# Self-ordering waits on ScalarE row sums and on the VectorE scale-maximum chain

A Trainium2 kernel in raw Bass, reviewed for correctness before it was run.

## The reference

~~~python
import numpy as np
import jax
import jax.numpy as jnp
def _softmax(x, axis=-1):
    return jax.nn.softmax(x, axis=axis)
def _gelu(x):
    return jax.nn.gelu(x, approximate=True)
def _silu(x):
    return jax.nn.silu(x)
def _sigmoid(x):
    return jax.nn.sigmoid(x)
def _layernorm(x, axis=-1, eps=1e-05):
    m = jnp.mean(x, axis=axis, keepdims=True)
    v = jnp.var(x, axis=axis, keepdims=True)
    return (x - m) / jnp.sqrt(v + eps)
def _scatter_add(tgt, idx, src, axis=0):
    return tgt.at[idx].add(src)
def _segment_sum(src, seg, n):
    return jax.ops.segment_sum(src, seg, n)
kernel_name = 'mk_xattn_ffn_d1_seqx_r4_eeae9d'
def setup_inputs(seed: int=0):
    np.random.seed(seed)
    _w = jnp.asarray
    def _rec_inputs():
        import jax
        import jax.numpy as jnp
        _rk = jax.random.key(seed)
        x = -0.000125 + 0.9999 * jax.random.normal(jax.random.fold_in(_rk, 1), (2, 512, 1024), jnp.float32)
        _lenS = 512 - jax.random.randint(jax.random.fold_in(_rk, 7), (2,), 0, max(1, 512 // 4) + 1, jnp.int32)
        _lenS2 = 1024 - jax.random.randint(jax.random.fold_in(_rk, 8), (2,), 0, max(1, 1024 // 4) + 1, jnp.int32)
        _ctx_4096P = jax.random.normal(jax.random.fold_in(_rk, 11), (2, 16, 1024), jnp.float32)
        _ctx_4096c = jax.random.dirichlet(jax.random.fold_in(_rk, 511), 0.3 * jnp.ones((16,), jnp.float32), (2, 1024))
        _ctx_4096t = jnp.einsum('bsk,bkd->bsd', _ctx_4096c, _ctx_4096P)
        _ctx_4096t = _ctx_4096t * jax.lax.rsqrt(jnp.mean(jnp.square(_ctx_4096t)) + 1e-12) * 0.953939
        ctx_4096 = -5.72187e-05 + 0.999849 * (_ctx_4096t + 0.3 * jax.random.normal(jax.random.fold_in(_rk, 611), (2, 1024, 1024), jnp.float32))
        return (x, ctx_4096)
    x, ctx_4096 = _rec_inputs()
    def _L0_xattn_setup():
        import jax, jax.numpy as jnp
        import numpy as np
        QMIN = 0.0
        QMAX = 255.0
        def fake_quant(x, scale, zp):
            s = scale.reshape(())
            z = zp.reshape(())
            q = jnp.clip(jnp.round(x / s + z), QMIN, QMAX)
            return (q - z) * s
        key = jax.random.key(seed)
        k1, k2 = jax.random.split(key)
        B, M, K, N = (4, 512, 1024, 1024)
        x1 = jax.random.normal(k1, (B, M, K), dtype=jnp.float32)
        x2 = jax.random.normal(k2, (B, K, N), dtype=jnp.float32)
        x1_scale = jnp.full((1,), 8.0 / 255.0, dtype=jnp.float32)
        x1_zp = jnp.full((1,), 128.0, dtype=jnp.float32)
        x2_scale = jnp.full((1,), 8.0 / 255.0, dtype=jnp.float32)
        x2_zp = jnp.full((1,), 128.0, dtype=jnp.float32)
        return {'x1': x1, 'x2': x2, 'x1_scale': x1_scale, 'x1_zp': x1_zp, 'x2_scale': x2_scale, 'x2_zp': x2_zp}
    _L0_xattn_all = _L0_xattn_setup()
    _L0_xattn_in = {k: v for k, v in _L0_xattn_all.items() if k in ('x1_scale', 'x1_zp', 'x2_scale', 'x2_zp')}
    del _L0_xattn_all
    def _L0_ffn_setup():
        import jax, jax.numpy as jnp
        import numpy as np
        GROUP = 64
        def dequant_q40(w, s, out_features, in_features):
            msb = w >> 4
            lsb = (w & 15 ^ 8) - 8
            g = jnp.concatenate([msb, lsb], axis=1).reshape(-1, GROUP)
            deq = g.astype(s.dtype) * s[:, None]
            return deq.reshape(out_features, in_features)
        key = jax.random.key(seed)
        ks = jax.random.split(key, 7)
        dim, hidden = (1024, 2752)
        B, S = (2, 512)
        def packed(k, din, dout):
            return jax.random.randint(k, (din * dout // GROUP // 2, GROUP), -128, 128, dtype=jnp.int32)
        def scales(k, din, dout):
            return (jax.random.uniform(k, (din * dout // GROUP,), dtype=jnp.float32) + 0.5) * 0.01
        x = jax.random.normal(ks[0], (B, S, dim), dtype=jnp.float32)
        w1 = packed(ks[1], dim, hidden)
        s1 = scales(ks[2], dim, hidden)
        w2 = packed(ks[3], hidden, dim)
        s2 = scales(ks[4], hidden, dim)
        w3 = packed(ks[5], dim, hidden)
        s3 = scales(ks[6], dim, hidden)
        return {'x': x, 'w1': w1, 's1': s1, 'w2': w2, 's2': s2, 'w3': w3, 's3': s3}
    _L0_ffn_all = _L0_ffn_setup()
    _L0_ffn_in = {k: v for k, v in _L0_ffn_all.items() if k in ('w1', 's1', 'w2', 's2', 'w3', 's3')}
    del _L0_ffn_all
    return {'x': x, 'ctx_4096': ctx_4096, 'L0_xattn_x1_scale': _L0_xattn_in['x1_scale'], 'L0_xattn_x1_zp': _L0_xattn_in['x1_zp'], 'L0_xattn_x2_scale': _L0_xattn_in['x2_scale'], 'L0_xattn_x2_zp': _L0_xattn_in['x2_zp'], 'L0_ffn_w1': _L0_ffn_in['w1'], 'L0_ffn_s1': _L0_ffn_in['s1'], 'L0_ffn_w2': _L0_ffn_in['w2'], 'L0_ffn_s2': _L0_ffn_in['s2'], 'L0_ffn_w3': _L0_ffn_in['w3'], 'L0_ffn_s3': _L0_ffn_in['s3']}
def reference(x, ctx_4096, L0_xattn_x1_scale, L0_xattn_x1_zp, L0_xattn_x2_scale, L0_xattn_x2_zp, L0_ffn_w1, L0_ffn_s1, L0_ffn_w2, L0_ffn_s2, L0_ffn_w3, L0_ffn_s3):
    import jax
    import jax.numpy as jnp
    def _L0_xattn_ref(x1, x2, x1_scale, x1_zp, x2_scale, x2_zp):
        import jax, jax.numpy as jnp
        import numpy as np
        QMIN = 0.0
        QMAX = 255.0
        def fake_quant(x, scale, zp):
            s = scale.reshape(())
            z = zp.reshape(())
            q = jnp.clip(jnp.round(x / s + z), QMIN, QMAX)
            return (q - z) * s
        q1 = fake_quant(x1, x1_scale, x1_zp)
        q2 = fake_quant(x2, x2_scale, x2_zp)
        return jnp.matmul(q1, q2)
    def _L0_ffn_ref(x, w1, s1, w2, s2, w3, s3):
        import jax, jax.numpy as jnp
        import numpy as np
        GROUP = 64
        def dequant_q40(w, s, out_features, in_features):
            msb = w >> 4
            lsb = (w & 15 ^ 8) - 8
            g = jnp.concatenate([msb, lsb], axis=1).reshape(-1, GROUP)
            deq = g.astype(s.dtype) * s[:, None]
            return deq.reshape(out_features, in_features)
        dim = x.shape[-1]
        hidden = w1.shape[0] * w1.shape[1] * 2 // dim
        W1 = dequant_q40(w1, s1, hidden, dim)
        W3 = dequant_q40(w3, s3, hidden, dim)
        W2 = dequant_q40(w2, s2, dim, hidden)
        a = jnp.einsum('bsd,hd->bsh', x, W1)
        b = jnp.einsum('bsd,hd->bsh', x, W3)
        h = jax.nn.silu(a) * b
        return jnp.einsum('bsh,dh->bsd', h, W2)
    x = x + _L0_xattn_ref(_layernorm(x, axis=-1), ctx_4096, L0_xattn_x1_scale, L0_xattn_x1_zp, L0_xattn_x2_scale, L0_xattn_x2_zp)
    x = x + _L0_ffn_ref(_layernorm(x, axis=-1), L0_ffn_w1, L0_ffn_s1, L0_ffn_w2, L0_ffn_s2, L0_ffn_w3, L0_ffn_s3)
    return x
_drawn_inputs = setup_inputs
def setup_inputs(seed=0):
    import zlib
    import numpy as np
    out = dict(_drawn_inputs(seed))
    spreads = {}
    factors = {}
    for name, (base, spread) in spreads.items():
        noise = np.random.default_rng([zlib.crc32(name.encode()), seed]).standard_normal(out[name].shape)
        drawn = base * np.exp(spread * noise) if base else spread * noise
        out[name] = jnp.asarray(drawn.astype(out[name].dtype))
    for name, factor in factors.items():
        out[name] = (out[name] * factor).astype(out[name].dtype)
    return out
~~~

## The kernel before

This version failed with a data race:

~~~text
RaceCondition: Single-core race (core 0)
WRITE(hT) without proper synchronization with prior op WRITE(hT) which is Activation instruction #7, but this WRITE is only synchronized with Activation instructions through #3.
Prior Instruction I-454 : ACT Activation wait:S[x_rounded]>=1 out=[dt.float16@hT_set+7168:[[8192, 128], [1, 1024]], dt.float32@rsum_set:[[8, 128], [1, 1]]] in=[dt.bfloat16@aq_set:[[2048, 128], [1, 1024]], 0, 1, 0] func=ActivationFunctionType.Identity  update:S[rsum_ok]++1
Current Instruction I-458 : ACT Activation wait:S[x_rounded]>=2 out=[dt.float16@hT_set+7168:[[8192, 128], [1, 1024]], dt.float32@rsum_set+1:[[8, 128], [1, 1]]] in=[dt.bfloat16@aq_set+1024:[[2048, 128], [1, 1024]], 0, 1, 0] func=ActivationFunctionType.Identity  update:S[rsum_ok]++1
~~~

~~~python
from contextlib import ExitStack
import concourse.bass as bass
from concourse import mybir
P = 128
Q = 32
NQ = P // Q
D = 1024
ROWS = 1024
NB = 2
TT = ROWS // P
TPB = TT // NB
HALF = 512
GROUP = 64
HID = 2752
NG = HID // GROUP
SLOTS = 11
PER_Q = 10
PAIRS = 5
KC = D // P
HB = HID // Q
UB = (D // 2) // Q
EPS = 1e-5
CENTER = 128.0
ROUND = float(2 ** 23)
X_SCALE = float(2 ** 10)
W_SCALE = float(2 ** 10)
H_SHIFT = 13
ALU = mybir.AluOpType
ACT = mybir.ActivationFunctionType
F32 = mybir.dt.float32
F16 = mybir.dt.float16
BF16 = mybir.dt.bfloat16
I32 = mybir.dt.int32
AX = mybir.AxisListType
RABS = bass.bass_isa.ReduceOp.absmax
def build(nc, x, ctx_in, s_x1, z_x1, s_x2, z_x2, w1, s1, w2, s2, w3, s3, out):
    x_rows = x.rearrange("b (t p) d -> p (b t) d", p=P)
    out_rows = out.rearrange("b (t p) d -> p (b t) d", p=P)
    ctx_rows = ctx_in.rearrange("b (k p) n -> p (b k) n", p=P)
    w13_rows = [w.rearrange("(h j) c -> h (j c)", j=8) for w in (w1, w3)]
    s13_rows = [s.rearrange("(b q g) -> q b g", q=Q, g=16) for s in (s1, s3)]
    w2_pairs = w2.rearrange("(b q i) c -> q b i c", q=Q, i=NG)
    s2_pairs = s2.rearrange("(b q g) -> q b g", q=Q, g=2 * NG)
    with ExitStack() as es:
        def sb(name, shape, dt):
            return es.enter_context(nc.sbuf_tensor(name, shape, dt))
        def sem(name):
            return es.enter_context(nc.semaphore(name))
        x2 = sb("x2", [P, TT, D], F32)
        xT = sb("xT", [P, 2, KC, ROWS], F16)
        w13T = sb("w13T", [P, 2, 2, 2, KC, 256], F16)
        w2T = sb("w2T", [P, 2, 2, 2, 2, HALF], F16)
        ctxq = w2T[:, :, :, :, :, :].rearrange("p a b c d n -> p (a b c d n)").bitcast(BF16) \
            .rearrange("p (k n) -> p k n", k=KC)
        hT = sb("hT", [P, 2, 2, 2, ROWS], F16)
        raw13 = sb("raw13", [P, 2, 2, NQ, 2, GROUP], I32)
        land = sb("land", [P, 4, D], F32)
        raw2 = land[:, 0:3, :].bitcast(I32)
        raw2e = raw2[:, 0, :].rearrange("p (b c) -> p b c", c=GROUP)
        raw2o = raw2[:, 1:3, :].rearrange("p t n -> p (t n)").rearrange("p (b i c) -> p b i c", i=2, c=GROUP)
        w4 = sb("w4", [P, 2, D], I32)
        wt = sb("wt", [P, 2, D], F32)
        hbuf = sb("hbuf", [P, 2, HALF], F32)
        vbuf = sb("vbuf", [P, 2, D], F32)
        aq = sb("aq", [P, 2, D], BF16)
        aT = sb("aT", [P, KC, HALF], BF16)
        ccol = sb("ccol", [P, 2, HALF], F32)
        s13n = hT[:, 0, 0, :, :].rearrange("p e n -> p (e n)").bitcast(F32)[:, 0:2 * HB * 4] \
            .rearrange("p (m b g) -> p m b g", m=2, g=4)
        s13 = sb("s13", [P, 2, SLOTS, 2, NQ, 4], F32)
        s2t = sb("s2t", [P, UB, 53], F32)
        s2l = sb("s2l", [P, UB, 44], F32)
        ident = sb("ident", [P, P], F32)
        identb = sb("identb", [P, P], BF16)
        ones = sb("ones", [P, P], BF16)
        cst = sb("cst", [P, 16], F32)
        stats = sb("stats", [P, TPB, 2, 6], F32)
        mv = sb("mv", [P, TPB, 2], F32)
        rst = sb("rst", [P, TPB], F32)
        lnA = sb("lnA", [P, NB, TPB], F32)
        lnB = sb("lnB", [P, NB, TPB], F32)
        ln2A = sb("ln2A", [P, NB, TPB], F32)
        rsum = sb("rsum", [P, NB, TPB], F32)
        rterm = sb("rterm", [P, NB, TPB], F32)
        smax = sb("smax", [P, 4], F32)
        gmax = sb("gmax", [P, 4], F32)
        sinv = sb("sinv", [P, 4], F32)
        sc = sb("sc", [P, 8], F32)
        ps = es.enter_context(nc.psum_tensor("ps", [P, 8, HALF], F32))
        S1, Z1, S2, Z2, R1, R2, D1, D2, S12, CS, CB, RS, TMP = range(13)
        def c(i):
            return cst[:, i:i + 1]
        CW1, CW3, CW2, SA, SH, SO = range(6)
        def k(i):
            return sc[:, i:i + 1]
        cst_in = sem("cst_in")
        x_in = [sem(f"x_in{t}") for t in range(TT)]
        ctx_in_s = [sem(f"ctx_in{r}") for r in range(4)]
        s13_in = sem("s13_in")
        s2_in = sem("s2_in")
        raw13_in = [sem("raw1_in"), sem("raw3_in")]
        raw2_in = sem("raw2_in")
        zeroed = sem("zeroed")
        consts = sem("consts")
        s13_sorted = sem("s13_sorted")
        vchain = sem("vchain")
        cst_ok = sem("cst_ok")
        smax_ok = sem("smax_ok")
        gmax_ok = sem("gmax_ok")
        sc_ok = sem("sc_ok")
        var_ok = sem("var_ok")
        std_ok = sem("std_ok")
        ln1_ok = sem("ln1_ok")
        x_scaled = sem("x_scaled")
        x_clamped = sem("x_clamped")
        x_rounded = sem("x_rounded")
        rsum_ok = sem("rsum_ok")
        rterm_ok = sem("rterm_ok")
        ctx_scaled = sem("ctx_scaled")
        ctx_clamped = sem("ctx_clamped")
        ctx_rounded = sem("ctx_rounded")
        aT_psum = sem("aT_psum")
        aT_ok = sem("aT_ok")
        s1_done = sem("s1_done")
        ccol_ok = sem("ccol_ok")
        s1_read = sem("s1_read")
        x2_ok = sem("x2_ok")
        xn_ok = sem("xn_ok")
        xT_psum = sem("xT_psum")
        xT_hi = sem("xT_hi")
        xT_lo = sem("xT_lo")
        unpacked = sem("unpacked")
        weighed = sem("weighed")
        turned = sem("turned")
        w_hi = sem("w_hi")
        w_lo = sem("w_lo")
        f1_done = sem("f1_done")
        silu_ok = sem("silu_ok")
        h_ok = sem("h_ok")
        h_hi = sem("h_hi")
        h_lo = sem("h_lo")
        f2_done = sem("f2_done")
        f2_added = sem("f2_added")
        out_done = sem("out_done")
        block = es.enter_context(nc.Block())
        def piece_up_odd(v):
            return 4 + 12 * v
        def piece_down(v):
            return 8 + 12 * v
        def piece_up_even(v):
            return 12 + 12 * v
        LAST_DOWN = 4 + 12 * PAIRS
        def s1_bank(h, o):
            return (5 * h + o) % 6
        @block.sync
        def _(sp):
            for i, a in enumerate((s_x1, z_x1, s_x2, z_x2)):
                sp.dma_start(cst[:, i:i + 1], a.partition_broadcast(P)).then_inc(cst_in, 16)
            def load_x(t):
                sp.dma_start(x2[:, t, :], x_rows[:, t, :]).then_inc(x_in[t], 16)
            def load_up(m, first):
                for aq_ in range(NQ):
                    for e in range(2):
                        lo, step, n = first
                        src = bass.AP(w13_rows[m].tensor, (lo + Q * e) * 512 + 128 * aq_,
                                      [[512, Q], [step * 512, n], [1, 128]])
                        sp.dma_start(raw13[Q * aq_:Q * aq_ + Q, m, e, 0:n, :, :].rearrange("p a j c -> p a (j c)"),
                                     src).then_inc(raw13_in[m], 16)
            def load_down(v):
                for a in range(NQ):
                    p0 = Q * a
                    even = bass.AP(w2.tensor, (5 * a + v) * GROUP, [[NG * GROUP, Q], [Q * NG * GROUP, UB], [1, GROUP]])
                    odd = bass.AP(w2.tensor, (5 * a + 21 + v) * GROUP,
                                  [[NG * GROUP, Q], [Q * NG * GROUP, UB], [1, 2 * GROUP]])
                    sp.dma_start(raw2e[p0:p0 + Q], even).then_inc(raw2_in, 16)
                    sp.dma_start(raw2o[p0:p0 + Q].rearrange("p b i c -> p b (i c)"), odd).then_inc(raw2_in, 16)
            def load_ctx(n):
                if n >= 4:
                    sp.wait_ge(ctx_rounded, n - 3)
                sp.dma_start(land[:, n % 4, :], ctx_rows[:, n, :]).then_inc(ctx_in_s[n % 4], 16)
            for t in range(TPB):
                load_x(t)
            for n in range(4):
                load_ctx(n)
            load_up(0, (0, PER_Q * GROUP, NQ))
            load_up(1, (0, PER_Q * GROUP, NQ))
            for m in range(2):
                for a in range(NQ):
                    sp.dma_start(s13n[Q * a:Q * a + Q, m, :, :], s13_rows[m][:, :, 4 * a:4 * a + 4]).then_inc(s13_in, 16)
            for a in range(NQ):
                sp.dma_start(s2t[Q * a:Q * a + Q, :, :], s2_pairs[:, :, PER_Q * a:PER_Q * a + 53]).then_inc(s2_in, 16)
            for a in range(3):
                sp.dma_start(s2l[Q * a:Q * a + Q, :, :], s2_pairs[:, :, 40 + a:84 + a]).then_inc(s2_in, 16)
            for n in range(4, KC):
                load_ctx(n)
            for t in range(TPB, TT):
                load_x(t)
            for m in range(2):
                sp.wait_ge(unpacked, 2 * m + 2)
                load_up(m, (GROUP, PER_Q * GROUP, NQ))
            for n in range(KC, 2 * KC):
                load_ctx(n)
            sp.wait_ge(ctx_rounded, 2 * KC)
            load_down(0)
            with sp.Fori(1, PAIRS) as v:
                for m in range(2):
                    sp.wait_ge(unpacked, 12 * v - 8 + 2 * m + 2)
                    load_up(m, (2 * v * GROUP, PER_Q * GROUP, NQ))
                sp.wait_ge(unpacked, 12 * v)
                load_down(v)
                for m in range(2):
                    sp.wait_ge(unpacked, 12 * v + 2 * m + 2)
                    load_up(m, ((2 * v + 1) * GROUP, PER_Q * GROUP, NQ))
            for m in range(2):
                sp.wait_ge(unpacked, piece_up_odd(PAIRS - 1) + 2 * m + 2)
                load_up(m, (PAIRS * 2 * NQ * GROUP, GROUP, 3))
            sp.wait_ge(unpacked, piece_down(PAIRS - 1) + 4)
            for a in range(3):
                p0 = Q * a
                for row, dst in (((40 + a) // 2, raw2e[p0:p0 + Q]), ((40 + a + NG) // 2, raw2o[p0:p0 + Q, :, 0, :])):
                    sp.dma_start(dst, w2_pairs[:, :, row, :]).then_inc(raw2_in, 16)
            for t in range(TT):
                sp.wait_ge(f2_added, 16 * PAIRS + 2 * t + 2)
                sp.dma_start(out_rows[:, t, :], x2[:, t, :]).then_inc(out_done, 16)
            sp.wait_ge(out_done, 16 * TT)
        @block.gpsimd
        def _(pool):
            nc.gpsimd.memset(ident[:, :], 0.0).then_inc(zeroed, 1)
            nc.gpsimd.memset(identb[:, :], 0.0).then_inc(zeroed, 1)
            nc.gpsimd.memset(s13[:, :, SLOTS - 1, :, :, :], 0.0).then_inc(zeroed, 1)
            nc.gpsimd.memset(ones[:, :], 1.0).then_inc(consts, 1)
            pool.wait_ge(zeroed, 3)
            for t in (ident, identb):
                nc.gpsimd.affine_select(out=t[:, :], in_=t[:, :], compare_op=ALU.not_equal, fill=1.0, base=0,
                                        pattern=[[-1, P]], channel_multiplier=1).then_inc(consts, 1)
            def clamp_x(b):
                for i in range(TPB):
                    n = TPB * b + i
                    pool.wait_ge(x_scaled, n + 1)
                    nc.gpsimd.tensor_scalar(vbuf[:, n % 2, :], vbuf[:, n % 2, :], 255.0, 0.0,
                                            ALU.min, ALU.max).then_inc(x_clamped, 1)
            def clamp_ctx(b):
                for n in range(KC * b, KC * b + KC):
                    pool.wait_ge(ctx_scaled, n + 1)
                    nc.gpsimd.tensor_scalar(land[:, n % 4, :], land[:, n % 4, :], 255.0, 0.0,
                                            ALU.min, ALU.max).then_inc(ctx_clamped, 1)
            clamp_x(0)
            clamp_ctx(0)
            pool.wait_ge(smax_ok, 1)
            nc.gpsimd.partition_all_reduce(gmax[:, :], smax[:, :], P, RABS).then_inc(gmax_ok, 1)
            clamp_x(1)
            clamp_ctx(1)
        @block.scalar
        def _(act):
            def std(n):
                act.wait_ge(var_ok, n + 1)
                nc.scalar.activation(rst[:, :], mv[:, :, 1], ACT.Sqrt).then_inc(std_ok, 1)
            def scale_x(b):
                act.wait_ge(ln1_ok, b + 1)
                for i in range(TPB):
                    n = TPB * b + i
                    if n >= 2:
                        act.wait_ge(x_rounded, n - 1)
                    nc.scalar.activation(vbuf[:, n % 2, :], x2[:, n, :], ACT.Identity, scale=lnA[:, b, i:i + 1],
                                         bias=lnB[:, b, i:i + 1]).then_inc(x_scaled, 1)
            def scale_ctx(b):
                for n in range(KC * b, KC * b + KC):
                    act.wait_ge(ctx_in_s[n % 4], 16 * (n // 4 + 1))
                    nc.scalar.activation(land[:, n % 4, :], land[:, n % 4, :], ACT.Identity, scale=c(R2),
                                         bias=c(Z2)).then_inc(ctx_scaled, 1)
            def copy_aT(b, i):
                n = TPB * b + i
                act.wait_ge(aT_psum, n + 1)
                nc.scalar.copy(aT[:, :, P * i:P * i + P],
                               ps[:, 6 + n % 2, :].bitcast(BF16).rearrange("p (k t) -> p k t", k=KC)).then_inc(aT_ok, 1)
            def row_sum(b, i):
                n = TPB * b + i
                act.wait_ge(x_rounded, n + 1)
                nc.scalar.activation(junk(b), aq[:, n % 2, :], ACT.Identity,
                                     accum_out=rsum[:, b, i:i + 1]).then_inc(rsum_ok, 1)
            def junk(b):
                return hT[:, 1, 1, 1, :]
            def col_sum(b, h):
                act.wait_ge(s1_done, 10 * b + 5 * h + 1)
                if b:
                    act.wait_ge(x2_ok, 4 * (2 * b + h - 1))
                nc.scalar.activation(ccol[:, h, :], ps[:, s1_bank(h, 0), :], ACT.Identity, scale=c(CS),
                                     bias=c(CB)).then_inc(ccol_ok, 1)
            def turn_x_hi(b):
                for j in range(2 * TPB):
                    n = 2 * TPB * b + j
                    tt, cc = TPB * b + j // 2, 4 * (j % 2)
                    act.wait_ge(xT_psum, n + 1)
                    nc.scalar.copy(xT[:, 0, cc:cc + 4, P * tt:P * tt + P],
                                   ps[:, 6 + j % 2, :].rearrange("p (k t) -> p k t", k=4)).then_inc(xT_hi, 1)
            def up_hi(first, sp_, m):
                for nib in range(2):
                    act.wait_ge(turned, first + nib + 1)
                    nc.scalar.activation(w13T[:, sp_, m, 0, 4 * nib:4 * nib + 4, :].rearrange("p k n -> p (k n)"),
                                         wt[:, nib, :], ACT.Identity, scale=k(CW1 + m)).then_inc(w_hi, 1)
            def down_hi(first, sp_, np_):
                for par in range(2):
                    act.wait_ge(turned, first + par + 1)
                    nc.scalar.activation(w2T[0:np_, sp_, 0, :, par, :],
                                         wt[0:np_, par, :].rearrange("p (e n) -> p e n", e=2), ACT.Identity,
                                         scale=sc[0:np_, CW2:CW2 + 1]).then_inc(w_hi, 1)
            def silu(pos, e, sp_, th):
                act.wait_ge(f1_done, pos + 1)
                nc.scalar.activation(hbuf[:, e, :], ps[:, 2 * e, :], ACT.Silu, scale=k(SA)).then_inc(silu_ok, 1)
                act.wait_ge(h_ok, pos + 1)
                nc.scalar.copy(hT[:, 0, sp_, e, HALF * th:HALF * th + HALF], hbuf[:, e, :]).then_inc(h_hi, 1)
            act.wait_ge(cst_ok, 1)
            std(0)
            scale_x(0)
            for i in range(TPB):
                copy_aT(0, i)
                row_sum(0, i)
            scale_ctx(0)
            act.wait_ge(sc_ok, 1)
            up_hi(0, 0, 0)
            up_hi(2, 0, 1)
            for h in range(2):
                col_sum(0, h)
            std(1)
            turn_x_hi(0)
            up_hi(4, 1, 0)
            silu(0, 0, 0, 0)
            up_hi(6, 1, 1)
            silu(1, 1, 0, 0)
            std(2)
            scale_x(1)
            for i in range(TPB):
                copy_aT(1, i)
                row_sum(1, i)
            scale_ctx(1)
            silu(2, 0, 1, 0)
            silu(3, 1, 1, 0)
            for h in range(2):
                col_sum(1, h)
            std(3)
            turn_x_hi(1)
            act.wait_ge(s1_done, 20)
            down_hi(8, 0, P)
            silu(4, 0, 0, 1)
            down_hi(10, 1, P)
            silu(5, 1, 0, 1)
            act.wait_ge(f1_done, 6)
            up_hi(12, 0, 0)
            silu(6, 0, 1, 1)
            up_hi(14, 0, 1)
            silu(7, 1, 1, 1)
            with act.Fori(1, PAIRS) as v:
                act.wait_ge(f1_done, 8 * v)
                up_hi(piece_up_odd(v), 1, 0)
                silu(8 * v, 0, 0, 0)
                up_hi(piece_up_odd(v) + 2, 1, 1)
                silu(8 * v + 1, 1, 0, 0)
                act.wait_ge(f2_done, 16 * v)
                down_hi(piece_down(v), 0, P)
                silu(8 * v + 2, 0, 0, 1)
                down_hi(piece_down(v) + 2, 1, P)
                silu(8 * v + 3, 1, 0, 1)
                act.wait_ge(f1_done, 8 * v + 4)
                up_hi(piece_up_even(v), 0, 0)
                silu(8 * v + 4, 0, 1, 0)
                up_hi(piece_up_even(v) + 2, 0, 1)
                silu(8 * v + 5, 1, 1, 0)
                silu(8 * v + 6, 0, 1, 1)
                silu(8 * v + 7, 1, 1, 1)
            act.wait_ge(f2_done, 16 * PAIRS)
            down_hi(LAST_DOWN, 0, 3 * Q)
            for g in range(4):
                silu(8 * PAIRS + g, g % 2, 0, g // 2)
        @block.vector
        def _(dve):
            links = [0]
            def link(ins):
                links[0] += 1
                ins.then_inc(vchain, 1)
                dve.wait_ge(vchain, links[0])
            def mean_var(b, again):
                for i in range(TPB):
                    t = TPB * b + i
                    if again:
                        dve.wait_ge(x2_ok, 8 * b + 4 + i + 1)
                    else:
                        dve.wait_ge(x_in[t], 16)
                    for h in range(2):
                        ins = nc.vector.bn_stats(stats[:, i, h, :], x2[:, t, HALF * h:HALF * h + HALF])
                    link(ins)
                    ins = nc.vector.bn_aggr(mv[:, i, :], stats[:, i, :, :].rearrange("p h s -> p (h s)"))
                link(ins)
                nc.vector.tensor_scalar_add(mv[:, :, 1], mv[:, :, 1], EPS).then_inc(var_ok, 1)
            def norm_for_quant(b):
                dve.wait_ge(std_ok, 2 * b + 1)
                link(nc.vector.reciprocal(rst[:, :], rst[:, :]))
                link(nc.vector.tensor_scalar(lnA[:, b, :], rst[:, :], c(R1), None, ALU.mult))
                link(nc.vector.tensor_tensor(lnB[:, b, :], mv[:, :, 0], lnA[:, b, :], ALU.mult))
                nc.vector.tensor_scalar(lnB[:, b, :], lnB[:, b, :], -1.0, c(Z1), ALU.mult, ALU.add).then_inc(ln1_ok, 1)
            def round_x(b):
                for i in range(TPB):
                    n = TPB * b + i
                    dve.wait_ge(x_clamped, n + 1)
                    if n >= 2:
                        dve.wait_ge(aT_psum, n - 1)
                        dve.wait_ge(rsum_ok, n - 1)
                    nc.vector.tensor_scalar(aq[:, n % 2, :], vbuf[:, n % 2, :], ROUND, ROUND + CENTER,
                                            ALU.add, ALU.subtract).then_inc(x_rounded, 1)
            def round_ctx(b):
                if b:
                    dve.wait_ge(s1_done, 10)
                for n in range(KC * b, KC * b + KC):
                    dve.wait_ge(ctx_clamped, n + 1)
                    nc.vector.tensor_scalar(ctxq[:, n % KC, :], land[:, n % 4, :], ROUND, ROUND + CENTER,
                                            ALU.add, ALU.subtract).then_inc(ctx_rounded, 1)
            def row_terms(b):
                dve.wait_ge(rsum_ok, TPB * (b + 1))
                nc.vector.tensor_scalar(rterm[:, b, :], rsum[:, b, :], c(RS), None, ALU.mult).then_inc(rterm_ok, 1)
            def residual(b):
                for h in range(2):
                    dve.wait_ge(ccol_ok, 2 * b + h + 1)
                    for i in range(TPB):
                        t = TPB * b + i
                        n = 8 * b + 4 * h + i
                        dve.wait_ge(s1_done, 10 * b + 5 * h + i + 2)
                        cols = x2[:, t, HALF * h:HALF * h + HALF]
                        nc.vector.scalar_tensor_tensor(cols, ps[:, s1_bank(h, i + 1), :], c(S12), cols,
                                                       ALU.mult, ALU.add).then_inc(s1_read, 1)
                        dve.wait_ge(s1_read, n + 1)
                        dve.wait_ge(rterm_ok, b + 1)
                        nc.vector.scalar_tensor_tensor(cols, cols, rterm[:, b, i:i + 1], ccol[:, h, :],
                                                       ALU.add, ALU.add).then_inc(x2_ok, 1)
            def norm_and_turn(b):
                dve.wait_ge(std_ok, 2 * b + 2)
                link(nc.vector.reciprocal(rst[:, :], rst[:, :]))
                link(nc.vector.tensor_scalar(ln2A[:, b, :], rst[:, :], X_SCALE, None, ALU.mult))
                for i in range(TPB + 1):
                    n = TPB * b + i
                    if i < TPB:
                        if i >= 2:
                            dve.wait_ge(xT_psum, 2 * (n - 1))
                        nc.vector.tensor_scalar(vbuf[:, n % 2, :].rearrange("p (f a r) -> p a f r", f=8, a=NQ),
                                                x2[:, n, :].rearrange("p (a f r) -> p a f r", a=NQ, f=8), mv[:, i, 0:1],
                                                ln2A[:, b, i:i + 1], ALU.subtract, ALU.mult).then_inc(xn_ok, 1)
                    if i:
                        for j in range(2):
                            tt, cc = n - 1, 4 * j
                            dve.wait_ge(xT_hi, 2 * tt + j + 1)
                            nc.vector.tensor_tensor(xT[:, 1, cc:cc + 4, P * tt:P * tt + P],
                                                    ps[:, 6 + j, :].rearrange("p (k t) -> p k t", k=4),
                                                    xT[:, 0, cc:cc + 4, P * tt:P * tt + P],
                                                    ALU.subtract).then_inc(xT_lo, 1)
            def unpack(dst, src, nib, piece=None):
                if nib == 0:
                    ins = nc.vector.tensor_scalar(dst, src, 4, None, ALU.arith_shift_right)
                else:
                    ins = nc.vector.tensor_scalar(dst, src, 28, 28, ALU.logical_shift_left, ALU.arith_shift_right)
                return ins
            def up_weights(first, s, sp_, m, loads):
                dve.wait_ge(raw13_in[m], loads)
                for nib in range(2):
                    unpack(w4[:, nib, :], raw13[:, m, :, :, :, :].rearrange("p e a j c -> p (e a j c)"),
                           nib).then_inc(unpacked, 1)
                for nib in range(2):
                    dve.wait_ge(unpacked, first + nib + 1)
                    v4 = w4[:, nib, :].rearrange("p (g c) -> p g c", c=GROUP)
                    sv = s13[:, m, bass.ds(s, 1), :, :, :].rearrange("p s e a (j n) -> p (s e a j) n", n=2)[:, :, nib:nib + 1]
                    nc.vector.tensor_tensor(v4.bitcast(F32), v4, sv.to_broadcast([P, 16, GROUP]),
                                            ALU.mult).then_inc(weighed, 1)
                for nib in range(2):
                    dve.wait_ge(weighed, first + nib + 1)
                    src = w4[:, nib, :].bitcast(F32).rearrange("p (b f r) -> p f b r", b=8, f=4)
                    nc.vector.transpose(wt[:, nib, :].rearrange("p (f b r) -> p f b r", f=4, b=8),
                                        src).then_inc(turned, 1)
                for nib in range(2):
                    dve.wait_ge(w_hi, first + nib + 1)
                    nc.vector.scalar_tensor_tensor(
                        w13T[:, sp_, m, 1, 4 * nib:4 * nib + 4, :].rearrange("p k n -> p (k n)"), wt[:, nib, :],
                        k(CW1 + m), w13T[:, sp_, m, 0, 4 * nib:4 * nib + 4, :].rearrange("p k n -> p (k n)"),
                        ALU.mult, ALU.subtract).then_inc(w_lo, 1)
            def down_rest(first, sp_, np_, scale_of):
                for par in range(2):
                    dve.wait_ge(unpacked, first + par + 1)
                    v4 = w4[0:np_, par, :].rearrange("p (b c) -> p b c", c=GROUP)
                    nc.vector.tensor_tensor(v4.bitcast(F32), v4, scale_of(par).to_broadcast([np_, UB, GROUP]),
                                            ALU.mult).then_inc(weighed, 1)
                for par in range(2):
                    dve.wait_ge(weighed, first + par + 1)
                    src = w4[0:np_, par, :].bitcast(F32).rearrange("p (b e r) -> p e b r", b=UB, e=2)
                    nc.vector.transpose(wt[0:np_, par, :].rearrange("p (e b r) -> p e b r", e=2, b=UB),
                                        src).then_inc(turned, 1)
                for par in range(2):
                    dve.wait_ge(w_hi, first + par + 1)
                    nc.vector.scalar_tensor_tensor(
                        w2T[0:np_, sp_, 1, :, par, :], wt[0:np_, par, :].rearrange("p (e n) -> p e n", e=2),
                        sc[0:np_, CW2:CW2 + 1], w2T[0:np_, sp_, 0, :, par, :], ALU.mult, ALU.subtract).then_inc(w_lo, 1)
            def down_weights(first, v, sp_):
                dve.wait_ge(raw2_in, 128 * v + 128)
                if sp_ == 0:
                    src = ((raw2e[:, :, :], 0), (raw2o[:, :, 0, :], 1))
                else:
                    src = ((raw2e[:, :, :], 1), (raw2o[:, :, 1, :], 0))
                for par, (packed, nib) in enumerate(src):
                    unpack(w4[:, par, :].rearrange("p (b c) -> p b c", c=GROUP), packed, nib).then_inc(unpacked, 1)
                down_rest(first, sp_, P, lambda par: s2t[:, :, bass.ds(2 * v + (NG * par + sp_), 1)])
            def hidden(pos, e, sp_, th):
                dve.wait_ge(silu_ok, pos + 1)
                nc.vector.scalar_tensor_tensor(hbuf[:, e, :], ps[:, 2 * e + 1, :], k(SH), hbuf[:, e, :],
                                               ALU.mult, ALU.mult).then_inc(h_ok, 1)
                dve.wait_ge(h_hi, pos + 1)
                cols = slice(HALF * th, HALF * th + HALF)
                nc.vector.tensor_tensor(hT[:, 1, sp_, e, cols], hbuf[:, e, :], hT[:, 0, sp_, e, cols],
                                        ALU.subtract).then_inc(h_lo, 1)
            def add_down(base):
                for j in range(16):
                    dve.wait_ge(f2_done, base + j + 1)
                    dst = x2[:, j // 2, j % 2:D:2]
                    nc.vector.scalar_tensor_tensor(dst, ps[:, 4 + j % 4, :], k(SO), dst,
                                                   ALU.mult, ALU.add).then_inc(f2_added, 1)
            dve.wait_ge(cst_in, 64)
            link(nc.vector.reciprocal(c(R1), c(S1)))
            link(nc.vector.reciprocal(c(R2), c(S2)))
            link(nc.vector.tensor_scalar(c(D1), c(Z1), -1.0, CENTER, ALU.mult, ALU.add))
            link(nc.vector.tensor_scalar(c(D2), c(Z2), -1.0, CENTER, ALU.mult, ALU.add))
            link(nc.vector.tensor_tensor(c(S12), c(S1), c(S2), ALU.mult))
            link(nc.vector.tensor_tensor(c(CS), c(S12), c(D1), ALU.mult))
            link(nc.vector.tensor_tensor(c(RS), c(S12), c(D2), ALU.mult))
            nc.vector.tensor_scalar(c(CB), c(RS), c(D1), float(D), ALU.mult, ALU.mult).then_inc(cst_ok, 1)
            mean_var(0, False)
            norm_for_quant(0)
            round_x(0)
            row_terms(0)
            dve.wait_ge(s13_in, 128)
            dve.wait_ge(zeroed, 3)
            for m in range(2):
                nc.vector.tensor_copy(
                    s13[:, m, 0:2 * PAIRS, :, :, :].rearrange("p s e a g -> p a (s e) g"),
                    s13n[:, m, 0:80, :].rearrange("p (a s) g -> p a s g", a=NQ)).then_inc(s13_sorted, 1)
                nc.vector.tensor_copy(
                    s13[:, m, 2 * PAIRS, :, 0:3, :].rearrange("p e a g -> p a e g"),
                    s13n[:, m, 80:86, :].rearrange("p (a e) g -> p a e g", a=3)).then_inc(s13_sorted, 1)
                nc.vector.tensor_reduce(smax[:, m:m + 1], s13n[:, m, :, :].rearrange("p b g -> p (b g)"), AX.X,
                                        ALU.max, apply_absolute_value=True)
            dve.wait_ge(s2_in, 112)
            nc.vector.memset(smax[:, 3:4], 0.0)
            nc.vector.tensor_reduce(smax[:, 2:3], s2t[:, :, :].rearrange("p b g -> p (b g)"), AX.X,
                                    ALU.max, apply_absolute_value=True)
            link(nc.vector.tensor_reduce(smax[0:3 * Q, 3:4], s2l[0:3 * Q, :, :].rearrange("p b g -> p (b g)"), AX.X,
                                         ALU.max, apply_absolute_value=True))
            nc.vector.tensor_tensor(smax[:, 2:3], smax[:, 2:3], smax[:, 3:4], ALU.max).then_inc(smax_ok, 1)
            round_ctx(0)
            dve.wait_ge(gmax_ok, 1)
            link(nc.vector.tensor_scalar(gmax[:, :], gmax[:, :], float(2.0 ** -40), None, ALU.max))
            link(nc.vector.tensor_scalar(gmax[:, :].bitcast(I32), gmax[:, :].bitcast(I32), 0x7F800000, None,
                                         ALU.bitwise_and))
            link(nc.vector.reciprocal(sinv[:, :], gmax[:, :]))
            link(nc.vector.tensor_scalar(sc[:, CW1:CW2 + 1], sinv[:, 0:3], W_SCALE, None, ALU.mult))
            link(nc.vector.tensor_scalar(k(SA), gmax[:, 0:1], 1.0 / (X_SCALE * W_SCALE), None, ALU.mult))
            link(nc.vector.tensor_scalar(k(SH), sinv[:, 0:1], 1.0 / (X_SCALE * W_SCALE * 2 ** H_SHIFT), None, ALU.mult))
            link(nc.vector.tensor_tensor(k(SO), gmax[:, 0:1], gmax[:, 1:2], ALU.mult))
            nc.vector.tensor_scalar(k(SO), k(SO), gmax[:, 2:3], float(2 ** H_SHIFT) / W_SCALE,
                                    ALU.mult, ALU.mult).then_inc(sc_ok, 1)
            dve.wait_ge(s13_sorted, 4)
            dve.wait_ge(sc_ok, 1)
            up_weights(0, 0, 0, 0, 128)
            up_weights(2, 0, 0, 1, 128)
            residual(0)
            mean_var(0, True)
            norm_and_turn(0)
            up_weights(4, 1, 1, 0, 256)
            hidden(0, 0, 0, 0)
            up_weights(6, 1, 1, 1, 256)
            hidden(1, 1, 0, 0)
            mean_var(1, False)
            norm_for_quant(1)
            round_x(1)
            row_terms(1)
            round_ctx(1)
            hidden(2, 0, 1, 0)
            hidden(3, 1, 1, 0)
            residual(1)
            mean_var(1, True)
            norm_and_turn(1)
            down_weights(8, 0, 0)
            hidden(4, 0, 0, 1)
            down_weights(10, 0, 1)
            hidden(5, 1, 0, 1)
            up_weights(12, 2, 0, 0, 384)
            hidden(6, 0, 1, 1)
            up_weights(14, 2, 0, 1, 384)
            hidden(7, 1, 1, 1)
            add_down(0)
            with dve.Fori(1, PAIRS) as v:
                up_weights(piece_up_odd(v), 2 * v + 1, 1, 0, 256 * v + 256)
                hidden(8 * v, 0, 0, 0)
                up_weights(piece_up_odd(v) + 2, 2 * v + 1, 1, 1, 256 * v + 256)
                hidden(8 * v + 1, 1, 0, 0)
                down_weights(piece_down(v), v, 0)
                hidden(8 * v + 2, 0, 0, 1)
                down_weights(piece_down(v) + 2, v, 1)
                hidden(8 * v + 3, 1, 0, 1)
                up_weights(piece_up_even(v), 2 * v + 2, 0, 0, 256 * v + 384)
                hidden(8 * v + 4, 0, 1, 0)
                up_weights(piece_up_even(v) + 2, 2 * v + 2, 0, 1, 256 * v + 384)
                hidden(8 * v + 5, 1, 1, 0)
                hidden(8 * v + 6, 0, 1, 1)
                hidden(8 * v + 7, 1, 1, 1)
                add_down(16 * v)
            dve.wait_ge(raw2_in, 128 * PAIRS + 96)
            for par, src in enumerate((raw2e, raw2o[:, :, 0, :])):
                for a in range(3):
                    nib = (40 + a + NG * par) % 2
                    p0 = Q * a
                    ins = unpack(w4[p0:p0 + Q, par, :].rearrange("p (b c) -> p b c", c=GROUP), src[p0:p0 + Q], nib)
                ins.then_inc(unpacked, 1)
            down_rest(LAST_DOWN, 0, 3 * Q, lambda par: s2l[0:3 * Q, :, NG * par:NG * par + 1])
            for g in range(4):
                hidden(8 * PAIRS + g, g % 2, 0, g // 2)
            add_down(16 * PAIRS)
        @block.tensor
        def _(pe):
            def turn_a(b):
                for i in range(TPB):
                    n = TPB * b + i
                    pe.wait_ge(x_rounded, n + 1)
                    if i >= 2:
                        pe.wait_ge(aT_ok, n - 1)
                    elif b:
                        pe.wait_ge(xT_lo, 2 * TPB * b)
                    bank = ps[:, 6 + n % 2, :].bitcast(BF16)
                    for kk in range(KC):
                        ins = nc.tensor.transpose(bank[:, P * kk:P * kk + P], aq[:, n % 2, P * kk:P * kk + P],
                                                  identb[:, :])
                    ins.then_inc(aT_psum, 1)
            def product_tile(h, o, kk):
                w = ones[:, :] if o == 0 else aT[:, kk, P * (o - 1):P * o]
                return nc.tensor.matmul(ps[:, s1_bank(h, o), :], w, ctxq[:, kk, HALF * h:HALF * h + HALF],
                                        start=(kk == 0), stop=(kk == KC - 1))
            def product(b):
                pe.wait_ge(aT_ok, TPB * (b + 1))
                if b:
                    pe.wait_ge(h_ok, 4)
                for kk in range(KC):
                    pe.wait_ge(ctx_rounded, KC * b + kk + 1)
                    for o in range(5):
                        ins = product_tile(0, o, kk)
                        if kk == KC - 1:
                            ins.then_inc(s1_done, 1)
                for o in range(5):
                    if o == 1:
                        pe.wait_ge(ccol_ok, 2 * b + 1)
                    if o >= 2:
                        pe.wait_ge(s1_read, 8 * b + o - 1)
                    for kk in range(KC):
                        ins = product_tile(1, o, kk)
                    ins.then_inc(s1_done, 1)
            def turn_x(b):
                for i in range(TPB):
                    n = TPB * b + i
                    pe.wait_ge(xn_ok, n + 1)
                    for j in range(2):
                        m = 2 * n + j
                        if i == 0:
                            pe.wait_ge(aT_ok, TPB * (b + 1))
                        else:
                            pe.wait_ge(xT_lo, m - 1)
                        for f in range(4):
                            at = P * (4 * (f // 2) + 2 * j + f % 2)
                            ins = nc.tensor.transpose(ps[:, 6 + j, P * f:P * f + P], vbuf[:, n % 2, at:at + P],
                                                      ident[:, :])
                        ins.then_inc(xT_psum, 1)
            def up(e, sp_, th):
                for m in range(2):
                    for kk in range(KC):
                        for wp, xp in ((0, 0), (0, 1), (1, 0)):
                            ins = nc.tensor.matmul(ps[:, 2 * e + m, :], w13T[:, sp_, m, wp, kk, P * e:P * e + P],
                                                   xT[:, xp, kk, HALF * th:HALF * th + HALF],
                                                   start=(kk == 0 and wp == 0 and xp == 0), stop=(kk == KC - 1 and wp == 1))
                ins.then_inc(f1_done, 1)
            def down_part(j, sp_, first, last):
                t, par = j // 2, j % 2
                for e in range(2):
                    for hp, wp in ((0, 0), (0, 1), (1, 0)):
                        ins = nc.tensor.matmul(ps[:, 4 + j % 4, :], hT[:, hp, sp_, e, P * t:P * t + P],
                                               w2T[:, sp_, wp, e, par, :],
                                               start=(first and e == 0 and hp == 0 and wp == 0),
                                               stop=(last and e == 1 and hp == 1))
                return ins
            def down(base, f1_base, w_ready):
                pe.wait_ge(w_lo, w_ready)
                pe.wait_ge(h_lo, f1_base - 1)
                for j in range(4):
                    down_part(j, 0, True, False)
                pe.wait_ge(h_lo, f1_base)
                for j in range(4):
                    down_part(j, 1, False, True).then_inc(f2_done, 1)
                for j in range(4, 16):
                    pe.wait_ge(f2_added, base + j - 3)
                    down_part(j, 0, True, False)
                    down_part(j, 1, False, True).then_inc(f2_done, 1)
            pe.wait_ge(consts, 3)
            turn_a(0)
            product(0)
            turn_x(0)
            pe.wait_ge(s1_read, 8)
            pe.wait_ge(xT_lo, 2 * TPB)
            pe.wait_ge(w_lo, 4)
            up(0, 0, 0)
            up(1, 0, 0)
            pe.wait_ge(w_lo, 8)
            for e in range(2):
                pe.wait_ge(h_ok, e + 1)
                up(e, 1, 0)
            turn_a(1)
            product(1)
            turn_x(1)
            pe.wait_ge(s1_read, 16)
            pe.wait_ge(xT_lo, 4 * TPB)
            for g in range(4):
                if g >= 2:
                    pe.wait_ge(h_ok, 4 + g - 1)
                up(g % 2, g // 2, 1)
            down(0, 8, piece_down(0) + 4)
            with pe.Fori(1, PAIRS) as v:
                pe.wait_ge(w_lo, 12 * v + 4)
                for g in range(8):
                    if g == 4:
                        pe.wait_ge(w_lo, 12 * v + 8)
                    pe.wait_ge(h_ok, 8 * v + g - 1)
                    up(g % 2, g // 4, (g // 2) % 2)
                pe.wait_ge(f2_added, 16 * v)
                down(16 * v, 8 * v + 8, 12 * v + 12)
            pe.wait_ge(w_lo, LAST_DOWN)
            for g in range(4):
                pe.wait_ge(h_ok, 8 * PAIRS + g - 1)
                up(g % 2, 0, g // 2)
            pe.wait_ge(w_lo, LAST_DOWN + 2)
            for j in range(16):
                pe.wait_ge(f2_added, 16 * PAIRS + j - 3)
                if j % 8 == 0:
                    pe.wait_ge(h_lo, 8 * PAIRS + 2 + j // 4)
                down_part(j, 0, True, True).then_inc(f2_done, 1)
_INS = ["x", "ctx_4096", "L0_xattn_x1_scale", "L0_xattn_x1_zp", "L0_xattn_x2_scale", "L0_xattn_x2_zp",
        "L0_ffn_w1", "L0_ffn_s1", "L0_ffn_w2", "L0_ffn_s2", "L0_ffn_w3", "L0_ffn_s3"]
def kernel(**inputs):
    import numpy as np
    import concourse.bacc as bacc
    from concourse.bass_utils import run_bass_kernel_spmd
    nc = bacc.Bacc("TRN2", target_bir_lowering=False, num_devices=1)
    arrays, args = {}, []
    for name in _INS:
        a = np.ascontiguousarray(inputs[name])
        arrays[f"in_{name}"] = a
        args.append(nc.dram_tensor(f"in_{name}", a.shape, mybir.dt.from_np(a.dtype), kind="ExternalInput").ap())
    out = nc.dram_tensor("out_0", (2, 512, 1024), F32, kind="ExternalOutput").ap()
    build(nc, *args, out)
    r = run_bass_kernel_spmd(nc, [arrays], core_ids=[0])
    return r.results[0]["out_0"]
~~~

## The change

The quantised row sums run as ScalarE Identity activations whose elementwise output goes to one scratch plane of `hT`, with the sum taken through `accum_out`. Each row sum now waits for the previous one to complete before it writes that plane again. On VectorE, the zero fill of the fourth `smax` column joins the `vchain` chain, so the 96-partition maximum that follows overwrites it in order. The arithmetic and the buffer layout are unchanged.

~~~diff
--- before.py
+++ after.py
@@ -275,8 +275,10 @@
                                ps[:, 6 + n % 2, :].bitcast(BF16).rearrange("p (k t) -> p k t", k=KC)).then_inc(aT_ok, 1)
             def row_sum(b, i):
                 n = TPB * b + i
                 act.wait_ge(x_rounded, n + 1)
+                if n:
+                    act.wait_ge(rsum_ok, n)
                 nc.scalar.activation(junk(b), aq[:, n % 2, :], ACT.Identity,
                                      accum_out=rsum[:, b, i:i + 1]).then_inc(rsum_ok, 1)
             def junk(b):
                 return hT[:, 1, 1, 1, :]
@@ -541,9 +543,9 @@
                     s13n[:, m, 80:86, :].rearrange("p (a e) g -> p a e g", a=3)).then_inc(s13_sorted, 1)
                 nc.vector.tensor_reduce(smax[:, m:m + 1], s13n[:, m, :, :].rearrange("p b g -> p (b g)"), AX.X,
                                         ALU.max, apply_absolute_value=True)
             dve.wait_ge(s2_in, 112)
-            nc.vector.memset(smax[:, 3:4], 0.0)
+            link(nc.vector.memset(smax[:, 3:4], 0.0))
             nc.vector.tensor_reduce(smax[:, 2:3], s2t[:, :, :].rearrange("p b g -> p (b g)"), AX.X,
                                     ALU.max, apply_absolute_value=True)
             link(nc.vector.tensor_reduce(smax[0:3 * Q, 3:4], s2l[0:3 * Q, :, :].rearrange("p b g -> p (b g)"), AX.X,
                                          ALU.max, apply_absolute_value=True))
~~~

## The check

The check is the build for the chip, then a run in the instruction-level simulator with its race detector on. The run must end, and the outputs must be finite and agree with the reference within bounds. The ways it can end:

A. it passes
B. a data race: two accesses to the same memory (SBUF, PSUM or DRAM) that nothing orders, a PSUM bank conflict among them
C. a semaphore race: a wait that different increments can meet, or an increment or clear that is not ordered with a wait and can change what the wait sees
D. deadlock or hang: instructions wait on each other for ever, whether the build finds the cycle, the simulator stops, or the run times out
E. NaN or inf turns up in an output or on the way
F. wrong values: finite, but they differ from the reference by more than the check allows
G. a read of memory that was never written or still holds another tile's data, or an access out of bounds
H. the build refuses the kernel: no space, an operand or instruction that the hardware rules do not allow, or a check of the builder such as low-precision accumulation
I. the chip stops the program with an error

## The review, before the run

**Changed waits.** `row_sum` index n runs 0..7 over both batches.
- `act.wait_ge(rsum_ok, n)` needs the n earlier row sums, all earlier in ScalarE program order, so it cannot block for ever. It covers n=4, which crosses batches.
- `rsum_ok` has one source. VectorE's `rsum_ok >= n-1` and `TPB * (b + 1)` keep their meaning.
- `link` on the memset adds one increment and one matching wait. No `link` call is inside a `Fori`, so the Python counter stays exact.

**Scratch plane `hT[:,1,1,1,:]`.** Its next writer is `hidden(3, 1, 1, 0)` on VectorE, after `row_terms(1)` has waited for `rsum_ok >= 8`. `s13n` occupies `hT[:,0,0]`, which is disjoint. PE first reads the plane in `down(0)`, behind `h_lo`.

**Other same-engine hazards.** The detector did not accept ScalarE's queue order for its two writes, so each rewrite below on ScalarE or VectorE is checked for a covering semaphore wait.
- `w4`/`wt`: the `unpacked`, `weighed` and `w_hi` waits order each stage and the next piece's overwrite.
- `hbuf`: `silu(pos)` follows ScalarE's wait for `h_ok >= pos`. That implies `hidden(pos-2)` finished, its low-part read included.
- `x2` in `residual`: `s1_read >= n+1` separates the two updates. In `add_down`, `f2_done` implies PE waited on `f2_added`. The tail's first wait is 77, which already covers the previous pass's j=0 write.
- `mv`, `rst`, `stats`, `gmax`, `sc`: linked, or ordered through `var_ok`/`std_ok` or, for the last write of `sc`, `sc_ok`.
- `smax`: columns 0 and 1 are disjoint and written once; column 2 is rewritten by the final maximum, behind the linked column 3 reduction, whose wait also covers the earlier column 2 reduction; column 3 is now ordered.

**Reuse across engines.**
- `vbuf`: `scale_x(1)` waits for `ln1_ok >= 2`. This follows `norm_and_turn(0)`, whose last waits are `xT_hi` 7 and 8, so PE has finished its transposes.
- `ctxq` aliases `w2T`: ScalarE waits for `s1_done >= 20` before `down_hi(8, ...)`.
- `land` aliases `raw2`: `load_down(0)` waits for `ctx_rounded >= 16`.
- `w13T`: `f1_done` 6, 8v and 8v+4 cover the readers of each half.
- `aq`: `aT_psum` and `rsum_ok >= n-1` cover both readers.

**PSUM.**
- First product: half 0 uses banks 0–4 and half 1 uses 5,0,1,2,3. Reuse waits for `ccol_ok` or `s1_read` of the right bank.
- Banks 6/7 pass from `aT_ok` to `xT_lo`, then to the down product.
- `up` waits for `h_ok` of the group two back; `down` waits for `f2_added >= base+j-3` with four banks.
- Open accumulation groups are in separate banks, so the Trainium skill's PSUM page rule on `first_mm` clearing a whole bank is respected.

**DMA counts.** `load_up` gives 8×16 = 128; the eleventh load needs 1408 = 256·4+384. `raw2_in` ends at 128·5+96. `s13_in` is 128 and `s2_in` is 112. Each reload of `raw13` and `raw2` follows an `unpacked` wait, so increments of successive loads cannot be confused.

**Deadlock.** ScalarE, VectorE and PE visit pieces and groups in compatible orders. SP issues the scale loads before `load_ctx(4)`, which depends on VectorE. Pool reaches the all-reduce after `clamp_ctx(0)`, while VectorE sends `smax_ok` before `round_ctx(0)`.

**Layouts and numerics.**
- The up transpose gives d = 256q+128(f//2)+64·nib+32(f%2)+i. The `at` expression in `turn_x` selects the same chunk.
- Even and odd W2 rows, nibbles and scale offsets agree with 43 groups per row.
- In the tail, quadrant 3 has zero scales, so its hidden values are zero against finite stale `w2T`.
- fp16 weights peak near 16,000, and integer product sums stay within 2^24. The high/low split keeps precision.

**Uninitialised reads.** `smax[96:128,3]` is zeroed; the tail uses partitions 0:96 of `s2l`, `w4` and `wt`. Index maxima are row 42 of 43 and hidden 2751 of 2752.

**Least trusted place.** The stretch after the second row sum, where the previous run stopped: the int32 nibble shifts, the four-dimensional `nc.vector.transpose`, and the register-indexed loop. These build, but no run shown has confirmed their results. No concrete fault was found there.

Chances: A 74%, B 10%, C 2%, D 3%, E 1%, F 6%, G 2%, H 1%, I 1%.

Forecast: A

## The result

The version passed the check.

## Why

**The earlier run decides the main point.** The version before stopped on two writes to `hT` at offset 7168, which is `(1*4+1*2+1)*1024`, the plane `hT[:, 1, 1, 1, :]`. The prior write waits for `x_rounded>=1` and the current one for `x_rounded>=2`, so they are row sums 0 and 1.

The message says the second was ordered only through Activation instruction #3. Counted from one, `std(0)` is #1, `scale_x(0)` is #2 to #5, the first `copy_aT` is #6 and row sum 0 is #7. `x_rounded >= 2` leads back through `x_clamped` to `x_scaled >= 2`, which is #3. ScalarE's own queue order was not accepted as ordering.

**Why the new wait closes it.** `act.wait_ge(rsum_ok, n)` requires all n earlier row sums to be complete, and only row sums increment `rsum_ok`.

The existing waits were one short. Row sum n needs `x_rounded >= n+1`, and that rounding waited for `dve.wait_ge(rsum_ok, n - 1)`. This orders row sum n after row sum n-2, not n-1. Of the seven consecutive pairs, only the one ending at n=4 was already ordered, because `row_terms(0)` waits for `rsum_ok` 4 before `round_x(1)` begins.

A wait for `n-1` would therefore have added nothing. A wait for `n+1` would have made each row sum wait for its own increment, and ScalarE would have hung.

**The scratch plane has no later conflict.** Its next user is `hidden(3, 1, 1, 0)`. VectorE reaches that after `row_terms(1)`, which waits for `rsum_ok` 8. Had a hidden group with slot 1 and e=1 run before that wait, the row-sum scratch could have overwritten its low part.

**The maximum column.** The memset fills 128 rows of `smax[:, 3:4]`, and the last reduction rewrites rows 0 to 95. `link(nc.vector.memset(smax[:, 3:4], 0.0))` puts a wait between them. `links` grows only outside the `Fori`, so each threshold matches a real increment. The final maximum also needs the column 2 reduction, which precedes the linked one on the same engine.

**Reused buffers.** `aq` has two slots. Tile n waits for `aT_psum` and `rsum_ok` at n-1, so both readers of tile n-2 have finished. `ctxq` shares bytes with `w2T`; `act.wait_ge(s1_done, 20)` keeps the first `down_hi` behind the last product.

**PSUM.** The down products rotate through banks 4 to 7. In the tail, j=0 takes bank 4, last read by j=12 of the pass with base 64. That read raises `f2_added` to 77, which is the tail's first threshold, `16 * PAIRS + j - 3`. PE has by then also waited for `w_lo` at `LAST_DOWN + 2`, which VectorE raises after that read in program order, so this threshold is not the only cover.

**Numbers.** Rounded operands lie in -128 to 127, which bf16 holds exactly. A sum of 1024 such products stays within 2^24. The rows past the last hidden unit have zero scales, from the memset of slot `SLOTS - 1`.

**Not settled.** The row-sum wait without the memset link was not run, so whether the detector would have reported that column is unknown. The two edits were not tested apart. The remaining orderings rest on reading the code and on one passing run.

## On a chip

A simulator pass does not by itself show the error of the chip's activation tables: the Trainium skill's page "ScalarE: Activation LUTs" says results are approximated to a per-function budget, and that the budget for Sqrt is loose. Sqrt here feeds the scale of a rounding step, so a value near a rounding boundary could land on the next integer. Nothing shown tells whether the simulator reproduces those tables or how the kernel behaves on a chip.

## The review in hindsight

The forecast was right. The deciding step was to read the new wait as a count: "needs the n earlier row sums, all earlier in ScalarE program order, so it cannot block for ever", together with "`rsum_ok` has one source". The first part excludes a hang caused by the new wait and the second makes the threshold mean exactly the previous writes. Treating same-engine order on ScalarE and VectorE as insufficient by itself, and then going through the other same-engine rewrites, was the right search after the earlier message.

There is one gap. The review does not show why the old waits fell short, although `dve.wait_ge(rsum_ok, n - 1)` and the printed "#3" allow it to be counted. That count would have shown that n is the smallest sufficient threshold for six of the seven pairs.

The least trusted place, the nibble shifts, transposes and register-indexed loop, held in the run. That was a fair choice, since the earlier run had stopped before reaching any of them.

## What to carry to other kernels

When an instruction is run only for its accumulator, treat its discarded elementwise output as a real write: repeated writes to one scratch area need a covering semaphore wait or an explicit drain between them, even on one engine, if the race detector is to accept them. Count how far the existing waits already reach, because a two-slot rotation orders a step after the one two back and can leave neighbours open. For a wait on an instruction's own semaphore, check both sides of the threshold: one too low leaves the immediately preceding write uncovered, and one too high waits for itself.
